# A change to a kernel

A Trainium2 kernel in raw Bass. Each change is traced through the code before it is run; then its result is given, and at the end why.

## The reference

~~~python
import numpy as np
import jax
import jax.numpy as jnp
def _softmax(x, axis=-1):
    return jax.nn.softmax(x, axis=axis)
def _gelu(x):
    return jax.nn.gelu(x, approximate=True)
def _silu(x):
    return jax.nn.silu(x)
def _sigmoid(x):
    return jax.nn.sigmoid(x)
def _layernorm(x, axis=-1, eps=1e-05):
    m = jnp.mean(x, axis=axis, keepdims=True)
    v = jnp.var(x, axis=axis, keepdims=True)
    return (x - m) / jnp.sqrt(v + eps)
def _scatter_add(tgt, idx, src, axis=0):
    return tgt.at[idx].add(src)
def _segment_sum(src, seg, n):
    return jax.ops.segment_sum(src, seg, n)
kernel_name = 'mk_flamingo_gated_d1_seqx_r4_712323'
def setup_inputs(seed: int=0):
    np.random.seed(seed)
    _w = jnp.asarray
    def _rec_inputs():
        import jax
        import jax.numpy as jnp
        _rk = jax.random.key(seed)
        x = -0.000125 + 0.9999 * jax.random.normal(jax.random.fold_in(_rk, 1), (2, 1024, 256), jnp.float32)
        _lenS = 1024 - jax.random.randint(jax.random.fold_in(_rk, 7), (2,), 0, max(1, 1024 // 4) + 1, jnp.int32)
        _lenS2 = 77 - jax.random.randint(jax.random.fold_in(_rk, 8), (2,), 0, max(1, 77 // 4) + 1, jnp.int32)
        _ctx_1024P = jax.random.normal(jax.random.fold_in(_rk, 11), (2, 16, 256), jnp.float32)
        _ctx_1024c = jax.random.dirichlet(jax.random.fold_in(_rk, 511), 0.3 * jnp.ones((16,), jnp.float32), (2, 77))
        _ctx_1024t = jnp.einsum('bsk,bkd->bsd', _ctx_1024c, _ctx_1024P)
        _ctx_1024t = _ctx_1024t * jax.lax.rsqrt(jnp.mean(jnp.square(_ctx_1024t)) + 1e-12) * 0.953939
        ctx_1024 = -1.52775e-05 + 0.999936 * (_ctx_1024t + 0.3 * jax.random.normal(jax.random.fold_in(_rk, 611), (2, 77, 256), jnp.float32))
        _validS = jnp.arange(1024)[None, :] < _lenS[:, None]
        _validS2 = jnp.arange(77)[None, :] < _lenS2[:, None]
        _causal = jnp.tril(jnp.ones((1024, 1024), dtype=bool))
        mask_BxS2_bk0 = jnp.logical_not(jnp.broadcast_to(_validS2[:, :], (2, 77)))
        _g = jax.random.normal(jax.random.fold_in(_rk, 9001), (2, 1), jnp.float32)
        _g = jnp.sign(_g) * jnp.maximum(jnp.abs(_g), 1.0) + (_g == 0) * 1.0
        g_xattn = _g[0]
        g_ffn = _g[1]
        return (x, ctx_1024, mask_BxS2_bk0, g_xattn, g_ffn)
    x, ctx_1024, mask_BxS2_bk0, g_xattn, g_ffn = _rec_inputs()
    def _L0_xattn_setup():
        import jax, jax.numpy as jnp
        import numpy as np
        B, L1, L2, H = (16, 512, 512, 256)
        key = jax.random.key(seed)
        kx, ky, km, kw, kb = jax.random.split(key, 5)
        x = jax.random.normal(kx, (B, L1, H), dtype=jnp.float32)
        y = jax.random.normal(ky, (B, L2, H), dtype=jnp.float32)
        y_mask = jax.random.randint(km, (B, L2), 0, 8) == 0
        stdv = 1.0 / np.sqrt(H)
        W = jax.random.uniform(kw, (H, H), minval=-stdv, maxval=stdv, dtype=jnp.float32)
        b = jax.random.uniform(kb, (H,), minval=-stdv, maxval=stdv, dtype=jnp.float32)
        return {'x': x, 'y': y, 'y_mask': y_mask, 'W': W, 'b': b}
    _L0_xattn_all = _L0_xattn_setup()
    _L0_xattn_in = {k: v for k, v in _L0_xattn_all.items() if k in ('W', 'b')}
    del _L0_xattn_all
    def _L0_ffn_setup():
        import jax, jax.numpy as jnp
        import numpy as np
        E = 8
        TOPK = 2
        H = 256
        I = 256
        ISH = I * 2
        B, S = (2, 256)
        key = jax.random.key(seed)
        ks = jax.random.split(key, 7)
        s = 0.02
        return {'hidden_states': jax.random.normal(ks[0], (B, S, H), jnp.float32), 'w_router': jax.random.normal(ks[1], (H, E), jnp.float32) * s, 'fc1_w': jax.random.normal(ks[2], (E, H, 2 * I), jnp.float32) * s, 'fc2_w': jax.random.normal(ks[3], (E, I, H), jnp.float32) * s, 'gate_w': jax.random.normal(ks[4], (H, ISH), jnp.float32) * s, 'up_w': jax.random.normal(ks[5], (H, ISH), jnp.float32) * s, 'down_w': jax.random.normal(ks[6], (ISH, H), jnp.float32) * s}
    _L0_ffn_all = _L0_ffn_setup()
    _L0_ffn_in = {k: v for k, v in _L0_ffn_all.items() if k in ('w_router', 'fc1_w', 'fc2_w', 'gate_w', 'up_w', 'down_w')}
    del _L0_ffn_all
    return {'x': x, 'ctx_1024': ctx_1024, 'mask_BxS2_bk0': mask_BxS2_bk0, 'g_xattn': g_xattn, 'g_ffn': g_ffn, 'L0_xattn_W': _L0_xattn_in['W'], 'L0_xattn_b': _L0_xattn_in['b'], 'L0_ffn_w_router': _L0_ffn_in['w_router'], 'L0_ffn_fc1_w': _L0_ffn_in['fc1_w'], 'L0_ffn_fc2_w': _L0_ffn_in['fc2_w'], 'L0_ffn_gate_w': _L0_ffn_in['gate_w'], 'L0_ffn_up_w': _L0_ffn_in['up_w'], 'L0_ffn_down_w': _L0_ffn_in['down_w']}
def reference(x, ctx_1024, mask_BxS2_bk0, g_xattn, g_ffn, L0_xattn_W, L0_xattn_b, L0_ffn_w_router, L0_ffn_fc1_w, L0_ffn_fc2_w, L0_ffn_gate_w, L0_ffn_up_w, L0_ffn_down_w):
    import jax
    import jax.numpy as jnp
    def _L0_xattn_ref(x, y, y_mask, W, b):
        import jax, jax.numpy as jnp
        import numpy as np
        B, L1, L2, H = (16, 512, 512, 256)
        x_proj = jax.nn.relu(jnp.einsum('bih,oh->bio', x, W) + b)
        y_proj = jax.nn.relu(jnp.einsum('bjh,oh->bjo', y, W) + b)
        scores = jnp.einsum('bih,bjh->bij', x_proj, y_proj)
        scores = jnp.where(y_mask[:, None, :], -jnp.inf, scores)
        alpha = jax.nn.softmax(scores, axis=-1)
        matched_seq = jnp.einsum('bij,bjh->bih', alpha, y)
        return matched_seq
    def _L0_ffn_ref(hidden_states, w_router, fc1_w, fc2_w, gate_w, up_w, down_w):
        import jax, jax.numpy as jnp
        import numpy as np
        E = 8
        TOPK = 2
        H = 256
        I = 256
        ISH = I * 2
        B, S = (2, 256)
        orig_shape = hidden_states.shape
        x = hidden_states.reshape(-1, orig_shape[-1])
        logits = x @ w_router
        top_logits, top_idx = jax.lax.top_k(logits, TOPK)
        scores = jax.nn.softmax(top_logits, axis=-1)
        flat_idx = top_idx.reshape(-1)
        sorted_idx = jnp.argsort(flat_idx)
        permuted = x[sorted_idx // TOPK]
        eid = flat_idx[sorted_idx]
        out_perm = jnp.zeros((permuted.shape[0], orig_shape[-1]), x.dtype)
        for e in range(E):
            m = (eid == e).astype(x.dtype)[:, None]
            h1 = permuted * m @ fc1_w[e]
            proj, gate = jnp.split(h1, 2, axis=-1)
            out_perm = out_perm + jax.nn.silu(proj) * gate @ fc2_w[e]
        unperm = jnp.zeros_like(out_perm).at[sorted_idx].set(out_perm)
        moe_out = (unperm.reshape(-1, TOPK, orig_shape[-1]) * scores[:, :, None]).sum(axis=1)
        moe_out = moe_out.reshape(orig_shape)
        shared = jax.nn.silu(hidden_states @ gate_w) * (hidden_states @ up_w) @ down_w
        return moe_out + shared
    x = x + jnp.tanh(g_xattn[0]) * _L0_xattn_ref(_layernorm(x, axis=-1), ctx_1024, mask_BxS2_bk0, L0_xattn_W, L0_xattn_b)
    x = x + jnp.tanh(g_ffn[0]) * _L0_ffn_ref(_layernorm(x, axis=-1), L0_ffn_w_router, L0_ffn_fc1_w, L0_ffn_fc2_w, L0_ffn_gate_w, L0_ffn_up_w, L0_ffn_down_w)
    return x
_drawn_inputs = setup_inputs
def setup_inputs(seed=0):
    import zlib
    import numpy as np
    out = dict(_drawn_inputs(seed))
    spreads = {}
    factors = {'L0_ffn_w_router': 7.616,
     'L0_ffn_fc1_w': 6.574,
     'L0_ffn_fc2_w': 6.602,
     'L0_ffn_gate_w': 3.303,
     'L0_ffn_up_w': 3.307,
     'L0_ffn_down_w': 3.268}
    for name, (base, spread) in spreads.items():
        noise = np.random.default_rng([zlib.crc32(name.encode()), seed]).standard_normal(out[name].shape)
        drawn = base * np.exp(spread * noise) if base else spread * noise
        out[name] = jnp.asarray(drawn.astype(out[name].dtype))
    for name, factor in factors.items():
        out[name] = (out[name] * factor).astype(out[name].dtype)
    return out
~~~

## The kernel

This version passes the check below. Parts that the changes do not touch are left out, as marked.

~~~python
import concourse.bass as bass
from concourse import mybir
from contextlib import ExitStack
# ... lines 4 to 9 stand in the diff
ACT = mybir.ActivationFunctionType
X = mybir.AxisListType.X
P = 128
B, S, D = 2, 1024, 256
# ... lines 14 to 16 left out
TOK = B * S
NT = TOK // P
TB = S // P
NG = 8
GT = NT // NG
GN = GT * P
K = D // P
FC = F // P
NS = 4
SN = TOK // NS
ST = SN // P
UNITS = NS * FC
# ... lines 29 to 34 stand in the diff
EPS = 1e-5
SCH = 6
WCH = 3 * E
CHUNKS = SCH + WCH
SLOTS = 4
LOADS = 8
SMALL = 2 + K + K * E
NH = 2
HT = NT // NH
IN_A = 7
HELD = 2
U0 = UNITS - HELD
MID = tuple(IN_A + 2 * i for i in range(5))
LAST = tuple(range(CHUNKS - 3, CHUNKS))
LATER = {3: 1, 4: 1, 5: 1, 6: 1, 7: 1, 8: 1, 9: 2, 10: 2, 11: 2, 12: 3}
# ... lines 50 to 55 stand in the diff
    parts_v = parts.rearrange("(k g p t) d -> k g p t d", k=2, g=NS, t=ST)
    with ExitStack() as ctx:
        here = [16640]
        def at_byte(name, shape, dt, byte):
            return nc.alloc_sbuf_tensor_at(name, shape, dt, offset=byte)
        def sb(name, shape, dt=F32):
            n = 1
            for d in shape[1:]:
                n *= d
            n *= 2 if dt is BF16 else 1 if dt is U8 else 4
            h = at_byte(name, shape, dt, here[0])
            here[0] += (n + 31) // 32 * 32
            return h
        def sem(name):
            return ctx.enter_context(nc.semaphore(name))
        ew_hi_at = here[0]
        ew_hi = sb("ew_hi", [P, WCH, 512], F32R)
        ew_lo_at = here[0]
        ew_lo = sb("ew_lo", [P, WCH, 512], F32R)
        sw_at = here[0]
        sw_hi = sb("sw_hi", [P, SCH, 512], F32R)
# ... lines 77 to 83 stand in the diff
        ht_lo = sb("ht_lo", [P, K, TOK], F32R)
        act = sb("act", [P, 2, 512])
        act_hi_at = here[0]
        act_hi = sb("act_hi", [P, 2, 512], F32R)
        act_lo_at = here[0]
        act_lo = sb("act_lo", [P, 2, 512], F32R)
        sw_raw = at_byte("sw_raw", [P, SCH, 512], F32, sw_at + SCH * 2048)
        ew_raw = at_byte("ew_raw", [P, WCH, 512], F32, ew_lo_at)
        a1 = ew_hi_at + 12 * 2048
        xn = [at_byte(f"xn{i}", [P, GT, D], F32, a1 + 2048 * i) for i in range(2)]
        xt_hi = [at_byte(f"xt_hi{i}", [P, K, GN], F32R, a1 + 4096 + 2048 * i) for i in range(2)]
        xt_lo = [at_byte(f"xt_lo{i}", [P, K, GN], F32R, act_lo_at + 2048 * i) for i in range(2)]
        xp = [at_byte(f"xp{i}", [P, K, GN], F32, a1 + 8192 + 2048 * i) for i in range(2)]
        wt = at_byte("wt", [P, K, D], F32, a1 + 12288)
        wt_hi = at_byte("wt_hi", [P, K, D], F32R, act_hi_at)
        wt_lo = at_byte("wt_lo", [P, K, D], F32R, act_hi_at + 2048)
# ... lines 100 to 119 left out
        m_xt_hi = at_byte("m_xt_hi", [P, 2, D], F32R, ht_hi_at)
        m_xt_lo = at_byte("m_xt_lo", [P, 2, D], F32R, ht_hi_at + 2048)
# ... lines 122 to 124 left out
        ident = sb("ident", [P, P])
        ones = sb("ones", [P, P], BF16)
        before = sb("before", [P, P], BF16)
# ... lines 128 to 132 left out
        tgh = sb("tgh", [P, 2])
# ... lines 134 to 144 left out
        nb2 = sb("nb2", [P, NT])
        s_max = sb("s_max", [P, NT])
        s_sum = sb("s_sum", [P, NT])
        s_inv = sb("s_inv", [P, NT])
        pick = sb("pick", [P, NT, E], BF16)
        mx = sb("mx", [P, 2, NT])
        idx = sb("idx", [P, 2, NT])
        wsm = sb("wsm", [P, 4, NT])
# ... lines 153 to 165 left out
        t_exp = sb("t_exp", [P, N_TILES])
        t_expm = sb("t_expm", [P, N_TILES])
        t_w = sb("t_w", [P, N_TILES], I32)
        t_off = sb("t_off", [P, N_TILES], I32)
        t_offf = sb("t_offf", [P, N_TILES])
        dst_tmp = sb("dst_tmp", [P, N_TILES])
        dst = sb("dst", [P, N_TILES], I32)
        w_t = sb("w_t", [P, N_TILES])
        pad_rows = sb("pad_rows", [P, ROW])
        assert here[0] <= 229376, here[0]
        bank = [ctx.enter_context(nc.psum_tensor(f"bank{i}", [P, 512], F32)) for i in range(8)]
# ... lines 177 to 194 stand in the diff
        def after(eng, name, value):
            if not (isinstance(value, int) and value <= 0):
                eng.wait_ge(s[name], value)
# ... lines 198 to 201 left out
        def at(t3, i):
            return t3[:, bass.ds(i, 1), :].rearrange("p a d -> p (a d)")
# ... lines 204 to 221 left out
        def _(sp):
            def load_x(g):
                b, t = g // (NG // B), GT * (g % (NG // B))
                sp.dma_start(acc[:, GT * g:GT * g + GT, :], x_v[b, :, t:t + GT, :]).then_inc(x_in[g], 16)
            sp.dma_start(acc[0:P // 2, 0:GT, :], x_v[0, 0:P // 2, 0:GT, :]).then_inc(x_in[0], 16)
            load_x(1)
            sp.dma_start(sm[:], small).then_inc(small_in, 16)
            sp.dma_start(mrow[:], mask).then_inc(mask_in, 16)
            sp.wait_ge(x_in[0], 32)
            for g in range(2, NG):
                load_x(g)
            for i in range(0, CHUNKS, 2):
                c = ORDER[i]
                to = sw_raw[:, c:c + 2, :] if c < SCH else ew_raw[:, c - SCH:c - SCH + 2, :]
                sp.dma_start(to, chunks[c:c + 2].rearrange("c p n -> p c n")).then_inc(chunk_in[i // 2], 16)
            after(sp, "const_r", 6)
            sp.dma_start(rows[PAD_ROW:PAD_ROW + P, :], pad_rows[:]).then_inc(s["pads"], 16)
            after(sp, "tb", 2)
            for e in range(E):
# ... lines 241 to 253 stand in the diff
                     for p in range(SLOTS)]
                for p in range(SLOTS):
                    sp.wait_ge(part_out[p], n[p])
                for g in range(NS):
                    if g >= 2:
                        sp.wait_ge(landed[g - 2], 16)
                    sp.dma_start(buf[:, ST * g:ST * g + ST, :], parts_v[part, g])\
                        .then_inc(landed[g], 16)
            for g in range(NS - 1):
                after(sp, "done", g + 1)
                b, t = g // (NS // B), ST * (g % (NS // B))
                sp.dma_start(out_v[b, :, t:t + ST, :], acc[:, ST * g:ST * g + ST, :]).then_inc(s["outs"], 16)
            after(sp, "dn_added", TOK // P)
            sp.dma_start(out_v[B - 1, :, TB - 2:TB, :], acc[:, NT - 2:NT, :]).then_inc(s["outs"], 16)
            for p in range(SLOTS):
                sp.wait_ge(part_out[p], 16 * ((N_TILES + SLOTS - 1 - p) // SLOTS))
            after(sp, "outs", 16 * (NS + 1))
        @block.gpsimd
        def _(pool):
            pool.memset(ident[:], 0.0).then_inc(s["const_i"], 1)
            pool.memset(half[:], -0.5).then_inc(s["const_m"], 1)
            pool.wait_ge(s["const_i"], 1)
            pool.affine_select(out=ident[:], in_=ident[:], compare_op=ALU.not_equal, fill=1.0, base=0,
                               pattern=[[-1, P]], channel_multiplier=1).then_inc(s["const_i"], 1)
            pool.wait_ge(s["const_m"], 1)
            pre = {"1": 0, "2": 0}
            def rstd(which, sl, ve, mv, nm, rs):
                n = sl.stop - sl.start
                pool.tensor_scalar(ve[:, sl], mv[:, sl, 1], EPS, None, ALU.add).then_inc(s["pre" + which], 1)
                pool.tensor_scalar(nm[:, sl], mv[:, sl, 0], -1.0, None, ALU.mult).then_inc(s["pre" + which], 1)
# ... lines 284 to 289 left out
            def norm_first(g):
                after(pool, "rstd1", g + 1)
                after(pool, "xt_ps", g - 1)
                for j in range(GT):
                    i = GT * g + j
                    pool.tensor_scalar(xn[g % 2][:, j, :], acc[:, i, :], nm1[:, i:i + 1], rs1[:, i:i + 1],
                                       ALU.add, ALU.mult).then_inc(s["xn_ready"], 1)
            def rstd_second(g):
                pool.wait_ge(s["mean2"], g + 1)
                sl = slice(GT * g, GT * g + GT)
                rstd("2", sl, ve2, mv2, nm2, rs2).then_inc(s["pow2"], 1)
                pool.wait_ge(s["pow2"], g + 1)
                pool.tensor_tensor(out=nb2[:, sl], in0=nm2[:, sl], in1=rs2[:, sl], op=ALU.mult).then_inc(s["rstd2"], 1)
# ... lines 303 to 312 left out
            def constants():
                pool.wait_ge(s["const_c"], 1)
                pool.affine_select(out=before[:], in_=ones[:], compare_op=ALU.is_gt, fill=0.0, base=0,
                                   pattern=[[1, P]], channel_multiplier=-1).then_inc(s["const_c"], 1)
                for t_, step_, n_, base_, by_row in ((e_m8, 1, E, -E, 0), (e_reg, REGION, E, 0, 0),
                                                     (tix, 1, N_TILES, 0, 0), (e9, 1, E + 1, 0, 0),
# ... lines 319 to 346 stand in the diff
                    ).then_inc(s["scattered"], 16)
            done = 0
            for t in range(NG):
                if t + 2 < NG:
                    norm_first(t + 2)
                if 0 <= t - 2:
# ... lines 353 to 389 left out
        def _(a):
            a.dma_start(acc[P // 2:P, 0:GT, :], x_v[0, P // 2:P, 0:GT, :]).then_inc(x_in[0], 16)
# ... lines 392 to 394 left out
            def hi(out_, in_, name):
                return a.activation(out_, in_, ACT.Identity).then_inc(s[name], 1)
# ... lines 397 to 401 left out
                    after(a, "tiles_known", 3)
# ... lines 403 to 408 left out
            def cut_context():
                a.wait_ge(y_in, 16)
                after(a, "tanh_g", 1)
                a.activation(y_hi[:], y_raw[:], ACT.Identity, scale=tg[0:J, 0:1]).then_inc(s["y_h"], 1)
# ... lines 413 to 421 left out
            def project_relu(g):
                after(a, "sc_ps", g - 1)
                for o in range(K):
                    after(a, "xp_ps", K * g + o + 1)
                    a.activation(xp[g % 2][:, o, :], BP[o][:, 0:GN], ACT.Relu, bias=bcol[:, o:o + 1])\
                        .then_inc(s["xp"], 1)
            def softmax_exp(g):
                after(a, "sc_max", g + 1)
                for j in range(GT):
                    i = GT * g + j
                    a.activation(s_in[g % 2][:, j, :], s_in[g % 2][:, j, :], ACT.Exp, bias=s_max[:, i:i + 1],
                                 accum_out=s_sum[:, i:i + 1]).then_inc(s["sc_exp"], 1)
            def copy_eT(g):
                after(a, "eT_ps", g + 1)
                after(a, "mt_ps", g - 1)
                hi(eT_hi[g % 2][:], bank[3][0:J, 0:GN], "eT_h")
            def norm_second(g):
# ... lines 439 to 446 stand in the diff
            def silu(n):
                after(a, "gate_ps", n + 1)
                after(a, "act_l", n - 1)
                a.activation(act[:, n % 2, :], GU[n % 2][0][:], ACT.Silu).then_inc(s["sil"], 1)
            def silu_hi(n):
                after(a, "prod", n + 1)
                after(a, "dn_ps", n - 1)
                hi(act_hi[:, n % 2, :], act[:, n % 2, :], "act_h")
            def weight_tanh(h):
                sl = slice(HT * h, HT * h + HT)
                after(a, "wts", 3 * (h + 1))
                a.activation(wsm[:, 3, sl], wsm[:, 2, sl], ACT.Tanh).then_inc(s["w_tanh"], 1)
# ... lines 459 to 478 left out
                for i in range(done, done + chunks_at(t)):
                    cut_hi(i)
                done += chunks_at(t)
# ... lines 482 to 491 stand in the diff
            turn_h(NG - 2)
            silu_hi(1)
            norm_second(NG - 1)
# ... lines 495 to 500 stand in the diff
                    weight_tanh(1)
                silu(n)
                more = 3 if n < 6 else 2
                for j in range(i, i + more):
# ... lines 505 to 514 stand in the diff
                a.activation(act[:, p, 0:I], M_H[p][:, 0:I], ACT.Silu).then_inc(s["m_sil"], 1)
            def m_a(t, p):
                after(a, "aT_ps", t + 1)
                after(a, "y2_ps", t - 1)
                hi(act_hi[:, p, 0:I], M_A[:, 0:I], "aT_h")
            def m_y(t, p):
                after(a, "y2_ps", t + 1)
                after(a, "w_f", t + 1)
                if t >= SLOTS:
                    a.wait_ge(part_out[t % SLOTS], 16 * (t // SLOTS))
# ... lines 525 to 532 stand in the diff
            m_x(2, 0)
            m_silu(1, 1)
            after(a, "dn_ps", U0)
            m_a(0, 0)
            m_x(3, 1)
            for t in range(2, N_TILES):
                m_silu(t, t % 2)
                m_a(t - 1, 1 - t % 2)
                if t + 2 < N_TILES:
                    m_x(t + 2, t % 2)
                m_y(t - 2, t % 2)
            m_a(N_TILES - 1, (N_TILES - 1) % 2)
            for t in (N_TILES - 2, N_TILES - 1):
                m_y(t, t % 2)
            after(a, "aT_ps", N_TILES)
# ... lines 548 to 553 left out
            a.dma_start(out_v[B - 1, :, TB - ST:TB - 2, :], acc[:, NT - ST:NT - 2, :]).then_inc(s["outs"], 16)
        @block.vector
        def _(v):
            TT, TS, STT = v.tensor_tensor, v.tensor_scalar, v.scalar_tensor_tensor
            def lo(out_, in_, hi_, name):
                return TT(out_, in_, hi_.bitcast(F32), ALU.subtract).then_inc(s[name], 1)
            def stats_first(g):
                v.wait_ge(x_in[g], 16 if g else 32)
                for j in range(GT):
                    v.bn_stats(st1[:, GT * g + j, :], acc[:, GT * g + j, :]).then_inc(s["stats1"], 1)
# ... lines 564 to 567 left out
            def softmax_in(g):
                after(v, "sc_ps", g + 1)
                after(v, "eT_ps", g - 1)
                TT(s_in[g % 2][:], bank[2][:, 0:GT * J].rearrange("p (t j) -> p t j", t=GT),
                   bc_mid(mbias[:, batch_of(g), :], GT), ALU.add).then_inc(s["sc_in"], 1)
                after(v, "sc_in", g + 1)
                v.tensor_reduce(s_max[:, GT * g:GT * g + GT], s_in[g % 2][:], X, ALU.max, negate=True)\
                    .then_inc(s["sc_max"], 1)
            def softmax_out(g):
                sl = slice(GT * g, GT * g + GT)
                after(v, "sc_exp", GT * (g + 1))
                v.reciprocal(s_inv[:, sl], s_sum[:, sl]).then_inc(s["s_inv"], 1)
            def residual(g):
                after(v, "mt_ps", g + 1)
                after(v, "s_inv", g + 1)
                for j in range(GT):
                    i = GT * g + j
                    STT(out=acc[:, i, :], in0=bank[4][:, j * D:j * D + D], scalar=s_inv[:, i:i + 1], in1=acc[:, i, :],
                        op0=ALU.mult, op1=ALU.add).then_inc(s["resid"], 1)
            def stats_second(g):
                for j in range(GT):
                    after(v, "resid", GT * g + j + 1)
                    v.bn_stats(st2[:, GT * g + j, :], acc[:, GT * g + j, :]).then_inc(s["stats2"], 1)
# ... lines 591 to 593 left out
                ins.then_inc(s["mean2"], 1)
# ... lines 595 to 601 left out
            def turn_h(g):
                after(v, "ht_h", g + 1)
                sl = slice(g * GN, (g + 1) * GN)
                lo(ht_lo[:, :, sl], bank[5][:].rearrange("p (k n) -> p k n", k=K), ht_hi[:, :, sl], "ht_l")
            def product(n):
                after(v, "sil", n + 1)
                after(v, "up_ps", n + 1)
                if n // FC < NS - 1:
                    TT(act[:, n % 2, :], act[:, n % 2, :], GU[n % 2][1][:], ALU.mult).then_inc(s["prod"], 1)
                else:
                    STT(out=act[:, n % 2, :], in0=act[:, n % 2, :], scalar=tg[:, 1:2], in1=GU[n % 2][1][:],
                        op0=ALU.mult, op1=ALU.mult).then_inc(s["prod"], 1)
            def product_lo(n):
                after(v, "act_h", n + 1)
                after(v, "dn_ps", n - 1)
                lo(act_lo[:, n % 2, :], act[:, n % 2, :], act_hi[:, n % 2, :], "act_l")
            def add_down(g):
                after(v, "dn_ps", FC * g + FC if g < NS - 1 else 0)
                for j in range(ST):
                    i = ST * g + j
                    down_ = BD[g][j // 2][:, (j % 2) * D:(j % 2) * D + D]
                    if g < NS - 1:
                        STT(out=acc[:, i, :], in0=down_, scalar=tg[:, 1:2], in1=acc[:, i, :],
                            op0=ALU.mult, op1=ALU.add).then_inc(s["dn_added"], 1)
                    else:
                        after(v, "last_ps", j // 2 + 1)
                        TT(acc[:, i, :], acc[:, i, :], down_, ALU.add).then_inc(s["dn_added"], 1)
            v.wait_ge(x_in[0], 32)
            for j in range(GT):
                v.bn_stats(st1[:, j, :], acc[:, j, :]).then_inc(s["stats1"], 1)
# ... lines 632 to 634 left out
                TS(ve1[:, j:j + 1], mv1[:, j, 1:2], EPS, None, ALU.add).then_inc(s["var_first"], 1)
# ... lines 636 to 647 left out
            TS(mbias[:], mrow[:], -BIG, None, ALU.mult).then_inc(s["mask_b"], 1)
# ... lines 649 to 651 left out
            TS(tgh[:, 0:1], tg[:, 1:2], 0.5, None, ALU.mult).then_inc(s["tg_half"], 1)
            TS(tgh[:, 1:2], tg[:, 1:2], -1.0 / TOK, None, ALU.mult).then_inc(s["tg_half"], 1)
# ... lines 654 to 663 left out
            def top(h, k):
                sl = slice(HT * h, HT * h + HT)
                then(v.tensor_reduce(mx[:, k, sl], lg[:], X, ALU.max))
                then(TT(qa[:], lg[:], bc_last(mx[:, k, sl], E), ALU.is_equal))
                then(TT(qa[:], qa[:], bc_mid(e_m8[:], HT), ALU.mult))
                then(v.tensor_reduce(idx[:, k, sl], qa[:], X, ALU.min))
                then(TT(oh[:, k], bc_mid(e_m8[:], HT), bc_last(idx[:, k, sl], E), ALU.is_equal))
            def first_choice(h):
                after(v, "lg_read", h + 1)
                then(TT(lg[:], lgx[:, :, 0:E], lgx[:, :, E:2 * E], ALU.add))
                top(h, 0)
            def second_choice(h):
                sl = slice(HT * h, HT * h + HT)
                then(STT(out=lg[:], in0=oh[:, 0], scalar=-BIG, in1=lg[:], op0=ALU.mult, op1=ALU.add))
                top(h, 1)
                TT(pick[:, sl, :], oh[:, 0], oh[:, 1], ALU.add).then_inc(s["picked"], 1)
            def weigh(h):
                sl = slice(HT * h, HT * h + HT)
# ... lines 682 to 688 stand in the diff
            def slots(h, ps):
                after(v, "rank_ps", h + 1)
                rk = ps[:, 0:HT * E].rearrange("p (t e) -> p t e", e=E)
                TT(place[:], rk, bc_mid(e_reg[:], HT), ALU.add).then_inc(s["placed"], 1)
                after(v, "placed", h + 1)
                then(TT(q[:].rearrange("p k t e -> p k (t e)"), oh[:].rearrange("p k t e -> p k (t e)"),
                        bc_mid(place[:].rearrange("p t e -> p (t e)"), 2), ALU.mult))
                then(v.tensor_reduce(slotf[:], q[:], X, ALU.add))
# ... lines 697 to 705 left out
            for t in range(1, NG):
# ... lines 707 to 713 left out
                if t == 1:
                    after(v, "y_h", 1)
                    STT(out=y_lo[:], in0=y_raw[:], scalar=tg[0:J, 0:1], in1=y_hi[:].bitcast(F32), op0=ALU.mult,
                        op1=ALU.subtract).then_inc(s["y_l"], 1)
# ... lines 718 to 765 left out
            v.tensor_copy(cnt[:], bank[5][:, HT * E:(HT + 1) * E]).then_inc(s["tb"], 1)
# ... lines 767 to 782 left out
            for k in range(2):
                TS(turns_f[:, k, :], down3[:], cum[:, 3, E - 2 + k:E - 1 + k], None, ALU.add).then_inc(s["tb"], 1)
# ... lines 785 to 789 left out
            TS(turns_n[:], turns_i[:], 2, 4, ALU.arith_shift_right, ALU.logical_shift_left).then_inc(s["tiles_known"], 1)
            then(TT(cmp9[:, :, 0:E], bc_mid(cum[:, 3, :], N_TILES), bc_last(tix[:], E), ALU.is_le), "tb")
            then(v.tensor_reduce(t_exp[:], cmp9[:, :, 0:E], X, ALU.add), "tb")
            TS(t_w[:], t_exp[:], float(E - 1), None, ALU.min).then_inc(s["tiles_known"], 1)
            TS(t_expm[:], t_exp[:], -float(E), None, ALU.add).then_inc(s["t_expm"], 1)
            then(TT(cum[:, 4, :], cum[:, 3, :], cum[:, 0, :], ALU.subtract), "tb")
            product(7)
            then(STT(out=cum[:, 2, :], in0=cum[:, 4, :], scalar=-float(P), in1=e_reg[:], op0=ALU.mult, op1=ALU.add), "tb")
            v.memset(cmp9b[:, :, E], float(PAD_ROW)).then_inc(s["tb"], 1)
            n["tb"] += 1
            then(STT(out=cmp9b[:, :, 0:E], in0=bc_last(tix[:], E), scalar=float(P), in1=bc_mid(cum[:, 2, :], N_TILES),
                     op0=ALU.mult, op1=ALU.add), "tb")
            product_lo(7)
            cut_later(7)
# ... lines 804 to 810 stand in the diff
                    add_down(u // FC - 1)
                cut_later(u)
# ... lines 813 to 829 stand in the diff
            def m_a(t, p):
# ... lines 831 to 838 stand in the diff
            m_x(2, 0)
            add_down(NS - 2)
            m_prod(1, 1)
# ... lines 842 to 845 left out
            for t in range(2, N_TILES):
                m_prod(t, t % 2)
                m_a(t - 1, 1 - t % 2)
                if t + 2 < N_TILES:
                    m_x(t + 2, t % 2)
                    m_dst(t + 2)
            m_a(N_TILES - 1, (N_TILES - 1) % 2)
            def add_low(g):
                sl = slice(ST * g, ST * g + ST)
                v.wait_ge(low_in[g], 16)
                after(v, "dn_added", ST * min(g + 1, NS - 1))
                TT(acc[:, sl, :], acc[:, sl, :], low_buf[:, sl, :], ALU.add).then_inc(s["low_added"], 1)
            def add_high(g):
                sl = slice(ST * g, ST * g + ST)
                v.wait_ge(high_in[g], 16)
                after(v, "low_added", g + 1)
                TT(acc[:, sl, :], acc[:, sl, :], high_buf[:, sl, :], ALU.add).then_inc(s["done"], 1)
# ... lines 863 to 877 left out
        def _(pe):
# ... lines 879 to 897 left out
            def turn_x(g):
# ... lines 899 to 906 left out
                ins.then_inc(s["xt_ps"], 1)
            def project(g):
# ... lines 909 to 911 left out
                for i, (w_, x_) in enumerate(((wt_hi, xt_hi), (wt_lo, xt_hi), (wt_hi, xt_lo))):
                    if i == 2:
                        after(pe, "xt_l", g + 1)
                    for o in range(K):
# ... lines 916 to 918 left out
                        if i == 2:
                            ins.then_inc(s["xp_ps"], 1)
            def scores(g):
# ... lines 922 to 929 left out
                ins.then_inc(s["sc_ps"], 1)
            def turn_e(g):
# ... lines 932 to 935 left out
                ins.then_inc(s["eT_ps"], 1)
            def matched(g):
                after(pe, "y_l", 1)
                after(pe, "eT_l", g + 1)
                after(pe, "resid", GT * g)
                b = batch_of(g)
                for j in range(GT):
                    ins = mm3(bank[4][:, j * D:j * D + D],
                              lambda k: both(eT_hi[g % 2], eT_lo[g % 2], full_, slice(j * P, j * P + P)),
                              lambda k: both(y_hi, y_lo, full_, b, full_), 1)
                ins.then_inc(s["mt_ps"], 1)
            def turn_h(g):
                after(pe, "h_ready", GT * (g + 1))
                after(pe, "yp_r", K)
                after(pe, "ht_l", g)
# ... lines 951 to 957 stand in the diff
                for j in range(GT):
                    i = GT * g + j
                    at_ = i * 2 * E
                    for k in range(K):
                        pe.matmul(bank[6][:, at_:at_ + 2 * E], ht_hi[:, k, i * P:(i + 1) * P], wr[:, k, :],
                                  start=k == 0, stop=False, skip_group_check=True)
                        ins = pe.matmul(bank[6][:, at_:at_ + E], ht_lo[:, k, i * P:(i + 1) * P], wr[:, k, 0:E],
                                        start=False, stop=k == K - 1, skip_group_check=True)
                ins.then_inc(s["lg_ps"], 1)
            def rank_in_tile(h, ps):
                here_ = HT * h
                pe.matmul(ps[:, 0:HT * E], before[:], pick[:, here_:here_ + HT, :].rearrange("p t e -> p (t e)"),
                          start=True, stop=False, skip_group_check=True)
            def rank_past(h, ps, j):
                t0, t1 = max(0, j + 1 - HT * h), HT + 1 if h == NH - 1 else HT
# ... lines 973 to 980 left out
            def shared_in(ps, n, c, name):
                g, f = n // FC, n % FC
                mm3(ps[:], lambda k: both(sw_hi, sw_lo, full_, c + k, slice(f * P, f * P + P)),
                    lambda k: both(ht_hi, ht_lo, full_, k, slice(g * SN, (g + 1) * SN)), K).then_inc(s[name], 1)
# ... lines 985 to 1048 left out
            def add_high():
                pe.wait_ge(high_in[NS - 1], 16)
# ... lines 1051 to 1092 left out
            after(pe, "eT_l", NG)
# ... lines 1094 to 1099 left out
            after(pe, "resid", NT)
# ... lines 1101 to 1103 left out
            turn_h(NG - 1)
            down(1)
            router(NG - 1)
# ... lines 1107 to 1119 stand in the diff
            def weights(e, c, lo_, hi_):
                return tuple(at(w, 3 * e + c)[:, lo_:hi_] for w in (ew_hi, ew_lo))
            def m_up(t, p, e):
                after(pe, "xT_l", t + 1)
                after(pe, "m_prod", t - 1)
                mm3(M_H[p][:], lambda k: both(m_xt_hi, m_xt_lo, full_, p, slice(k * P, k * P + P)),
                    lambda k: weights(e, k, 0, 512), K).then_inc(s["h1_ps"], 1)
            def m_turn_a(t, p):
                after(pe, "m_prod", t + 1)
                after(pe, "aT_l", t)
                for k in range(K):
                    ins = pe.transpose(M_A[:, k * P:(k + 1) * P], act[:, p, k * P:(k + 1) * P], ident[:])
                ins.then_inc(s["aT_ps"], 1)
            def m_down(t, p, e):
                after(pe, "aT_l", t + 1)
                after(pe, "y_sb", t - 1)
                mm3(M_Y[p][:, 0:D], lambda k: both(act_hi, act_lo, full_, p, slice(k * P, k * P + P)),
                    lambda k: weights(e, 2, k * D, k * D + D), K).then_inc(s["y2_ps"], 1)
            after(pe, "slots", NH)
# ... lines 1139 to 1168 stand in the diff
                    e.append(expert_of(t + 1))
                    m_up(t + 1, 1 - p, e[t + 1])
            m_turn_a(N_TILES - 1, (N_TILES - 1) % 2)
            for t in (N_TILES - 2, N_TILES - 1):
                m_down(t, t % 2, e[t])
            after(pe, "aT_l", N_TILES)
            gate_up(U0)
            after(pe, "m_prod", N_TILES)
            gate_up(U0 + 1)
            down(U0)
            down(U0 + 1)
# ... lines 1180 to 1212 left out
~~~

## The check

Each version is built for the chip and then run in the instruction-level simulator with its race detector on. The run must end, and the outputs must be finite and agree with the reference within bounds. A version can fail by a data race, a semaphore race, a deadlock, NaN or inf, wrong values, a read of memory that it has not written, or a refusal by the build. The simulator fills memory that was never written with NaN and refuses most reads of bytes that still belong to an earlier tile. The race detector takes semaphore waits and drains, with what follows from them, as order. Queue order serves between TensorE's matmuls and transposes, except in the row-tile case below; on another engine it does not order a compute instruction's write after an earlier compute instruction's read, whatever the distance. It also counts as data races, when nothing orders them, two engines on one PSUM bank and 32-partition quadrant, reads included; two matmuls from different row tiles of one tiling mode into one bank and quadrant; and two Pool instructions in which different Q7 cores both read or both write the same 16 partitions, the cores being counted from each operand's start partition. A wait on an engine's compute instruction covers its earlier compute instructions. Most reads of SBUF or PSUM bytes last written under another tensor's name are refused, padding included.

## Change 1, to the kernel above

~~~diff
--- before.py
+++ after.py
@@ -4,6 +4,7 @@
 F32 = mybir.dt.float32
 F32R = mybir.dt.float32r
 BF16 = mybir.dt.bfloat16
+U16 = mybir.dt.uint16
 I32 = mybir.dt.int32
 U8 = mybir.dt.uint8
 ALU = mybir.AluOpType
@@ -29,6 +30,7 @@
 REGION = TOK + P
 PAD_ROW = E * REGION
 ROW = D + 4
+F0, F1, F2, F3 = D // 2, D // 2 + 1, ROW - 2, ROW - 1
 N_TILES = (2 * TOK + E * (P - 1)) // P
 NOWHERE = 1.0e6
 BIG = 1.0e30
@@ -50,6 +52,7 @@
 ORDER = list(range(SCH + 8)) + list(range(SCH + 12, CHUNKS)) + list(range(SCH + 8, SCH + 12))
 def build(nc, x, ctx_t, ctx_in, mask, small, W_t, chunks, out):
     rows = nc.dram_tensor("rows", [PAD_ROW + P, ROW], F32).ap()
+    halves = rows.bitcast(U16).rearrange("s (h c) -> (s h) c", h=2)
     parts = nc.dram_tensor("parts", [2 * TOK, D], F32).ap()
     x_v = x.rearrange("b (p t) d -> b p t d", t=TB)
     out_v = out.rearrange("b (p t) d -> b p t d", t=TB)
@@ -77,7 +80,11 @@
         sw_lo = sb("sw_lo", [P, SCH, 512], F32R)
         acc = sb("acc", [P, NT, D])
         hrows_at = here[0]
-        hrows = sb("hrows", [P, NT, ROW])
+        hrows = sb("hrows", [P, NT + GT, ROW])
+        hsplit = hrows[:].rearrange("p i (k c) -> p i k c", k=K)
+        hplane = hrows[:].bitcast(U16).rearrange("p i (h c) -> p i h c", h=2)
+        xt = at_byte("xt", [P, LOADS, K, P], F32, hrows_at)
+        xinfo = at_byte("xinfo", [P, LOADS, 4], F32, hrows_at + LOADS * 1024)
         ht_hi_at = here[0]
         ht_hi = sb("ht_hi", [P, K, TOK], F32R)
         ht_lo_at = here[0]
@@ -177,18 +184,19 @@
         GU = ((bank[0], bank[1]), (bank[2], bank[3]))
         BD = ((bank[4], bank[7]), (bank[5], bank[6]), (bank[4], bank[7]), (bank[5], bank[6]))
         BP = (bank[1], bank[7])
-        M_H, M_Y, M_A, M_X = (bank[2], bank[3]), (bank[4], bank[7]), bank[1], bank[0]
+        M_H, M_Y, M_A = (bank[2], bank[3]), (bank[4], bank[7]), bank[1]
         names = """const_i const_c const_r const_m stats1 mean1 mean_first var_first rstd_first pre1 rstd1 xn_first xn_ready yp_ps yp_r tanh_g tg_half mask_b wr_h wr_l
-            xt_ps xt_h xt_l wt_h wt_l y_h y_l xp_ps xp sc_ps sc_in sc_max sc_exp eT_ps eT_h eT_l mt_ps s_inv resid stats2 mean2 pre2 pow2 rstd2 h_ready
+            xt_ps xt_h xt_l wt_h wt_l y_h y_l xp_ps xp sc_ps sc_in sc_max sc_exp eT_ps eT_h eT_l mt_ps s_inv resid stats2 mean2 pre2 pow2 rstd2 h_ready h_planes
             hT_ps ht_h ht_l lg_ps lg_read rt picked rank_ps placed wts low_expert w_sign w_tanh fields slots t_expm scattered pads tb tiles_known
             chunk_h chunk_lp chunk_lv gate_ps up_ps sil prod act_h act_l dn_ps dn_added
-            xT_ps xT_h xT_l h1_ps m_sil m_prod aT_ps aT_h aT_l y2_ps y_sb dst_t dst_f w_f
+            xT_h xT_l h1_ps m_sil m_prod aT_ps aT_h aT_l y2_ps y_sb dst_t dst_f w_f
             low_added done last_ps outs""".split()
         s = {n: sem(n) for n in names}
         x_in = [sem(f"x_in{g}") for g in range(NG)]
         small_in, wt_in, yT_in, y_in, mask_in = (sem(n) for n in ("small_in", "wt_in", "yT_in", "y_in", "mask_in"))
         chunk_in = [sem(f"chunk_in{i}") for i in range(CHUNKS // 2)]
         tile_in = [sem(f"tile_in{i}") for i in range(LOADS)]
+        info_in = [sem(f"info_in{i}") for i in range(LOADS)]
         part_out = [sem(f"part_out{i}") for i in range(SLOTS)]
         low_in = [sem(f"low_in{g}") for g in range(NS)]
         high_in = [sem(f"high_in{g}") for g in range(NS)]
@@ -241,13 +249,17 @@
                 c = sp.value_load(cnti[0:1, 0, e:e + 1], min_val=0, max_val=TOK)
                 sp.dma_start(rows[bass.ds(c + e * REGION, P), :], pad_rows[:]).then_inc(s["pads"], 16)
             after(sp, "pads", 16 * (E + 1))
+            after(sp, "tiles_known", 3)
+            off = [sp.value_load(t_off[0:1, t:t + 1], min_val=0, max_val=2 * PAD_ROW) for t in range(N_TILES)]
             after(sp, "scattered", 16 * 2 * NT)
-            after(sp, "tiles_known", 3)
             for t in range(N_TILES):
-                after(sp, "xT_ps", t - LOADS + 1)
+                i = t % LOADS
+                after(sp, "xT_l", t - LOADS + 1)
                 after(sp, "w_f", t - LOADS + 1)
-                off = sp.value_load(t_off[0:1, t:t + 1], min_val=0, max_val=PAD_ROW)
-                sp.dma_start(hrows[:, t % LOADS, :], rows[bass.ds(off, P), :]).then_inc(tile_in[t % LOADS], 16)
+                sp.dma_start_transpose(xt[:, i].bitcast(U16), halves[bass.ds(off[t], 2 * P), 0:D]).then_inc(tile_in[i], 16)
+                sp.dma_start(xinfo[:, i, :].rearrange("p (h f) -> p h f", h=2),
+                             halves[bass.ds(off[t], 2 * P), D:ROW].bitcast(F32).rearrange("(p h) f -> p h f", h=2))\
+                    .then_inc(info_in[i], 16)
             for part, landed, buf in ((0, low_in, low_buf), (1, high_in, high_buf)):
                 least = (TOK if part == 0 else 2 * TOK) // P // SLOTS
                 n = [sp.value_load(turns_n[0:1, part, p:p + 1], min_val=16 * least, max_val=16 * N_TILES)
@@ -319,28 +331,28 @@
                                                      (down3, -1, SLOTS, SLOTS - 1, 0)):
                     pool.iota(t_[:], pattern=[[step_, n_]], base=base_, channel_multiplier=by_row,
                               allow_small_or_imprecise_dtypes=True).then_inc(s["const_c"], 1)
-                pool.iota(hrows[:, :, D].rearrange("p (g t) -> p g t", g=NS), pattern=[[SN, NS], [1, ST]], base=0,
+                pool.iota(hrows[:, 0:NT, F0].rearrange("p (g t) -> p g t", g=NS), pattern=[[SN, NS], [1, ST]], base=0,
                           channel_multiplier=ST, allow_small_or_imprecise_dtypes=True).then_inc(s["const_r"], 1)
-                pool.memset(pad_rows[:, 0:D], 0.0).then_inc(s["const_r"], 1)
-                pool.memset(pad_rows[:, D:D + 1], NOWHERE).then_inc(s["const_r"], 1)
-                pool.memset(pad_rows[:, D + 1:ROW], 0.0).then_inc(s["const_r"], 3)
+                pool.memset(pad_rows[:, 0:F0], 0.0).then_inc(s["const_r"], 1)
+                pool.memset(pad_rows[:, F0:F1], NOWHERE).then_inc(s["const_r"], 1)
+                pool.memset(pad_rows[:, F1:ROW], 0.0).then_inc(s["const_r"], 3)
             def weight_fields(h):
                 sl = slice(HT * h, HT * h + HT)
                 after(pool, "tg_half", 2)
                 after(pool, "w_tanh", h + 1)
-                pool.tensor_scalar(hrows[:, sl, D + 2], wsm[:, 3, sl], tgh[:, 0:1], tgh[:, 0:1], ALU.mult, ALU.add)\
+                pool.tensor_scalar(hrows[:, sl, F2], wsm[:, 3, sl], tgh[:, 0:1], tgh[:, 0:1], ALU.mult, ALU.add)\
                     .then_inc(s["fields"], 1)
-                pool.tensor_scalar(hrows[:, sl, D + 3], wsm[:, 3, sl], tgh[:, 1:2], None, ALU.mult)\
+                pool.tensor_scalar(hrows[:, sl, F3], wsm[:, 3, sl], tgh[:, 1:2], None, ALU.mult)\
                     .then_inc(s["fields"], 1)
             def scatter(h, n0, n1):
                 if n0 == 0:
-                    after(pool, "h_ready", HT * (h + 1))
                     after(pool, "fields", 2 * (h + 1))
                     after(pool, "low_expert", h + 1)
                     after(pool, "const_r", 6)
                     after(pool, "slots", h + 1)
                 for n in range(n0, n1):
                     k, i = n % 2, n // 2
+                    after(pool, "h_planes", 2 * ((HT * h + i) // GT + 1))
                     pool.indirect_dma_start(
                         out=rows, out_offset=bass.IndirectOffsetOnAxis(ap=slot[:, h, k, i:i + 1], axis=0),
                         in_=hrows[:, HT * h + i, :], in_offset=None, bounds_check=PAD_ROW - 1, oob_is_err=False,
@@ -439,8 +451,17 @@
                 after(a, "rstd2", g + 1)
                 for j in range(GT):
                     i = GT * g + j
-                    a.activation(hrows[:, i, 0:D], acc[:, i, :], ACT.Identity, bias=nb2[:, i:i + 1],
+                    a.activation(hsplit[:, i + GT, :, 0:P], acc[:, i, :].rearrange("p (k c) -> p k c", k=K), ACT.Identity, bias=nb2[:, i:i + 1],
                                  scale=rs2[:, i:i + 1]).then_inc(s["h_ready"], 1)
+            def planes(g):
+                after(a, "h_ready", GT * (g + 1))
+                after(a, "hT_ps", g)
+                after(a, "h_planes", 2 * g)
+                i = GT * g
+                for h in range(2):
+                    a.copy(hplane[:, i:i + GT, h, 0:D].rearrange("p i (k c) -> p i k c", k=K),
+                           hsplit[:, i + GT:i + 2 * GT, :, 0:P].bitcast(U16).rearrange("p i k (c h) -> p i k c h", h=2)[:, :, :, :, h])\
+                        .then_inc(s["h_planes"], 1)
             def turn_h(g):
                 after(a, "hT_ps", g + 1)
                 hi(ht_hi[:, :, g * GN:(g + 1) * GN], bank[5][:].rearrange("p (k n) -> p k n", k=K), "ht_h")
@@ -482,10 +503,14 @@
             norm_second(NG - 3)
             softmax_exp(NG - 1)
             turn_h(NG - 4)
+            planes(0)
             copy_eT(NG - 1)
             weight_tanh(0)
             silu(0)
             turn_h(NG - 3)
+            planes(1)
+            planes(2)
+            planes(3)
             norm_second(NG - 2)
             silu(1)
             silu_hi(0)
@@ -495,6 +520,8 @@
             silu(2)
             turn_h(NG - 1)
             silu_hi(2)
+            planes(4)
+            planes(5)
             i = IN_A
             for n in range(3, U0 - 1):
                 if n == 5:
@@ -505,10 +532,13 @@
                     cut_hi(j)
                 i += more
                 silu_hi(n)
+                if n == 3:
+                    planes(6)
+                    planes(7)
             def m_x(t, p):
-                after(a, "xT_ps", t + 1)
+                a.wait_ge(tile_in[t % LOADS], 16 * (t // LOADS + 1))
                 after(a, "h1_ps", t - 1)
-                hi(m_xt_hi[:, p, :], M_X[:, 0:D], "xT_h")
+                hi(m_xt_hi[:, p, :], xt[:, t % LOADS].rearrange("p k n -> p (k n)"), "xT_h")
             def m_silu(t, p):
                 after(a, "h1_ps", t + 1)
                 after(a, "aT_ps", t - 1)
@@ -525,8 +555,8 @@
                 a.activation(y_out[:, t % SLOTS, :], M_Y[p][:, 0:D], ACT.Identity, scale=w_t[:, t:t + 1])\
                     .then_inc(s["y_sb"], 1)
             silu(U0 - 1)
+            silu_hi(U0 - 1)
             m_x(0, 0)
-            silu_hi(U0 - 1)
             m_x(1, 1)
             after(a, "act_l", U0)
             m_silu(0, 0)
@@ -682,7 +712,7 @@
                 after(v, "picked", h + 1)
                 TT(wsm[:, 0, sl], idx[:, 0, sl], idx[:, 1, sl], ALU.is_lt).then_inc(s["wts"], 1)
                 TT(wsm[:, 1, sl], mx[:, 0, sl], mx[:, 1, sl], ALU.subtract).then_inc(s["wts"], 1)
-                TT(hrows[:, sl, D + 1], idx[:, 0, sl], idx[:, 1, sl], ALU.min).then_inc(s["low_expert"], 1)
+                TT(hrows[:, sl, F1], idx[:, 0, sl], idx[:, 1, sl], ALU.min).then_inc(s["low_expert"], 1)
                 after(v, "wts", 3 * h + 2)
                 STT(out=wsm[:, 2, sl], in0=wsm[:, 0, sl], scalar=-0.5, in1=wsm[:, 1, sl], op0=ALU.add, op1=ALU.mult)\
                     .then_inc(s["wts"], 1)
@@ -804,7 +834,7 @@
             then(TT(cmp9[:], bc_mid(e9[:], N_TILES), bc_last(t_exp[:], E + 1), ALU.is_equal), "tb")
             then(TT(cmp9b[:], cmp9b[:], cmp9[:], ALU.mult), "tb")
             then(v.tensor_reduce(t_offf[:], cmp9b[:], X, ALU.add), "tb")
-            v.tensor_copy(t_off[:], t_offf[:]).then_inc(s["tiles_known"], 1)
+            TS(t_off[:], t_offf[:], 2.0, None, ALU.mult).then_inc(s["tiles_known"], 1)
             for u in range(8, U0 - 1):
                 product(u)
                 if u % FC == 1:
@@ -813,17 +843,17 @@
                 product_lo(u)
             def m_x(t, p):
                 after(v, "xT_h", t + 1)
-                lo(m_xt_lo[:, p, :], M_X[:, 0:D], m_xt_hi[:, p, :], "xT_l")
+                lo(m_xt_lo[:, p, :], xt[:, t % LOADS].rearrange("p k n -> p (k n)"), m_xt_hi[:, p, :], "xT_l")
             def m_dst(t):
                 i = t % LOADS
-                v.wait_ge(tile_in[i], 16 * (t // LOADS + 1))
+                v.wait_ge(info_in[i], 16 * (t // LOADS + 1))
                 after(v, "t_expm", 1)
-                TS(dst_tmp[:, t:t + 1], hrows[:, i, D + 1:D + 2], t_expm[:, t:t + 1], float(TOK),
+                TS(dst_tmp[:, t:t + 1], xinfo[:, i, 1:2], t_expm[:, t:t + 1], float(TOK),
                    ALU.not_equal, ALU.mult).then_inc(s["dst_t"], 1)
                 after(v, "dst_t", t + 1)
-                TT(dst[:, t:t + 1], dst_tmp[:, t:t + 1], hrows[:, i, D:D + 1], ALU.add).then_inc(s["dst_f"], 1)
-                STT(out=w_t[:, t:t + 1], in0=dst_tmp[:, t:t + 1], scalar=hrows[:, i, D + 3:D + 4],
-                    in1=hrows[:, i, D + 2:D + 3], op0=ALU.mult, op1=ALU.add).then_inc(s["w_f"], 1)
+                TT(dst[:, t:t + 1], dst_tmp[:, t:t + 1], xinfo[:, i, 0:1], ALU.add).then_inc(s["dst_f"], 1)
+                STT(out=w_t[:, t:t + 1], in0=dst_tmp[:, t:t + 1], scalar=xinfo[:, i, 3:4],
+                    in1=xinfo[:, i, 2:3], op0=ALU.mult, op1=ALU.add).then_inc(s["w_f"], 1)
             def m_prod(t, p):
                 after(v, "m_sil", t + 1)
                 TT(act[:, p, 0:I], act[:, p, 0:I], M_H[p][:, I:2 * I], ALU.mult).then_inc(s["m_prod"], 1)
@@ -831,8 +861,8 @@
                 after(v, "aT_h", t + 1)
                 lo(act_lo[:, p, 0:I], M_A[:, 0:I], act_hi[:, p, 0:I], "aT_l")
             product(U0 - 1)
+            product_lo(U0 - 1)
             m_x(0, 0)
-            product_lo(U0 - 1)
             m_x(1, 1)
             m_dst(0)
             m_prod(0, 0)
@@ -951,7 +981,7 @@
                 for k in range(K):
                     for j in range(GT):
                         ins = pe.transpose(bank[5][:, k * GN + j * P:k * GN + j * P + P],
-                                           hrows[:, GT * g + j, k * P:(k + 1) * P], ident[:])
+                                           hsplit[:, GT * g + GT + j, k, 0:P], ident[:])
                 ins.then_inc(s["hT_ps"], 1)
             def router(g):
                 after(pe, "ht_l", g + 1)
@@ -1107,13 +1137,6 @@
             gate_up(3)
             for n in range(4, U0 - 1):
                 gate_up_down(n, n - 2)
-            def m_turn_x(t, p):
-                i = t % LOADS
-                pe.wait_ge(tile_in[i], 16 * (t // LOADS + 1))
-                after(pe, "xT_l", t)
-                for k in range(K):
-                    ins = pe.transpose(M_X[:, k * P:(k + 1) * P], hrows[:, i, k * P:(k + 1) * P], ident[:])
-                ins.then_inc(s["xT_ps"], 1)
             def expert_of(t):
                 return nc.values_load(t_w[0:1, bass.ds(t, 1)], engines=(mybir.EngineType.PE,), min_val=0,
                                       max_val=E - 1, skip_runtime_bounds_check_because="t_w is held to 0..E-1")
@@ -1139,30 +1162,23 @@
             after(pe, "tb", 1)
             gate_up(U0 - 1)
             down(U0 - 3)
-            after(pe, "sil", U0 - 1)
-            m_turn_x(0, 0)
             down(U0 - 2)
-            m_turn_x(1, 1)
             after(pe, "chunk_lp", IN_A + len(MID + LAST))
             after(pe, "chunk_lv", CHUNKS - IN_A - len(MID + LAST))
             after(pe, "sil", U0)
             after(pe, "tiles_known", 3)
             e = [expert_of(0)]
             m_up(0, 0, e[0])
-            m_turn_x(2, 0)
             down(U0 - 1)
             after(pe, "prod", U0)
             e.append(expert_of(1))
             m_up(1, 1, e[1])
-            m_turn_x(3, 1)
             m_turn_a(0, 0)
             e.append(expert_of(2))
             m_up(2, 0, e[2])
             after(pe, "dn_added", ST * 3)
             for t in range(2, N_TILES):
                 p = t % 2
-                if t + 2 < N_TILES:
-                    m_turn_x(t + 2, p)
                 m_turn_a(t - 1, 1 - p)
                 m_down(t - 2, p, e[t - 2])
                 if t + 1 < N_TILES:
~~~

### Trace

1. Hunks in order.
- `U16` and the constants `F0, F1, F2, F3` = 128, 129, 258, 259 (`ROW` = 260) are added.
- `halves` is the DRAM tensor `rows` seen as two 260-element u16 rows per slot.
- `hrows` grows to 18 rows. `hsplit` and `hplane` are views of it, and `xt` and `xinfo` are placed at `hrows_at`.
- `M_X` and `xT_ps` go; `h_planes` and 8 `info_in` come.
- SP hoists 39 offset loads, then issues a transposing DMA and a small info DMA per tile.
- Pool fields move to F0..F3, and `scatter` waits on `h_planes`.
- ACT: `norm_second` writes row i+2, `planes(g)` is new, and `m_x` reads `xt`.
- DVE: `low_expert` goes to F1, `t_off` is doubled, and `m_x` and `m_dst` read `xt` and `xinfo`.
- PE: `turn_h` reads `hsplit`, and `m_turn_x` with its waits is gone.

2. Does the row format agree on both sides? A row is 520 u16. Half 0 is u16 0..259: 256 plane values, then floats 128 and 129. Half 1 is u16 260..519: 256 values in floats 130..257, then floats 258 and 259. These are F0, F1 and F2, F3. `xinfo` takes `D:ROW` of each half, so its columns 0..3 are token, low expert, base weight and delta weight. `m_dst` reads 1, 0, 3, 2 in the old roles of D+1, D, D+3, D+2.

3. Is `planes` exact? Source: rows i+2 and i+3, floats 130k..130k+127, as u16 `(c h)`, picking h. Destination: half h, position 128k+c. ScalarE computes in fp32, which holds every integer to 65535, so u16 to u16 keeps the bits. Each side is partition plus at most three free dims, in SBUF. The destination covers floats 0..127 and 130..257, so field writes by Pool and DVE touch other bytes.

4. Overlap inside `hrows`. `planes(g)` writes rows 2g and 2g+1; for g ≥ 1 these hold group g-1's raw floats. Their readers are the PE transposes of g-1 and the copies of `planes(g-1)`. The first is held by `after(a, "hT_ps", g)`, since group g-1 raises it to g; the second by `after(a, "h_planes", 2 * g)`. g=0 has no raw data in rows 0 and 1. g=3 writes rows 6, 7 and reads 8, 9, with hT_ps ≥ 3. g=7 writes 14, 15 and reads 16, 17. The two copies of one group write disjoint halves. Its own input is covered by `after(a, "h_ready", GT * (g + 1))`. All 18 rows are in bounds.

5. Does the scatter read finished rows? For h=1, i=7 it waits 2*(15//2+1) = 16, all planes. For h=0, i=0 it waits 2. The other fields keep their waits. `const_r` still totals 1+1+1+3 = 6.

6. Could the new Pool wait close a cycle? `planes(1..3)` stand after `silu(0)` and `turn_h(5)`, and before `norm_second(6)`. For h=1, `fields` already needs `weight_tanh(1)` at n == 5, later than `planes(7)` at n == 3, so nothing stricter arises. For h=0 the wait is stricter than before; Pool's order of scatter against `rstd_second` and chunk cuts is left out. The printed ACT waits there are gate_ps 1 and hT_ps 6, whose `h_ready` inputs are already issued. No cycle is visible.

7. Does the DMA transpose give the right floats? Input is [256, 256] u16 and row 2j+h is half h of slot j. Column 128k+p goes to partition p, block k, position 2j+h. Read as fp32, `xt[p, i, k, j]` is feature 128k+p of slot j, low half first. That equals the removed PE transposes' layout. The Trainium skill asks for a 2-byte type, an SBUF destination, HWDGE, 32-byte alignment and a multiple of 16. SP issues it; 16640 and every `sb` size are multiples of 32, and slots step by 1024. Only SP issues printed transposes, so two streams do not meet. Whether the builder takes the 3-D output and the bitcast after a register slice is not shown; the shapes and strides (260 u16 to 130 fp32) divide evenly.

8. Offsets. `TS(t_off, ..., 2.0)` gives at most 2*17408 = 34816, the `max_val`; adding 256 rows reaches 35072 = 2*(17408+128), the end of `halves`. `tiles_known` 3 now precedes the loads. All 39 offsets are held at once on SP. The same number of loads existed before, but register pressure is a build risk that no printed line measures.

9. Aliasing of `xt`: 8*1024 + 8*16 = 8320 bytes, exactly eight old rows. The first write follows `scattered` = 512, which follows all planes. Raw rows 2..7 were read by PE under hT_ps, waited by later planes. The old tile loads used these same 8320 bytes. Names: `xt` is filled by the transpose and `xinfo` by its DMA before any read. Whether left-out lines hold other users of `hrows_at` is not shown.

10. Slot reuse. Load t=8 waits xT_l ≥ 1 and w_f ≥ 1. `xT_l` follows `xT_h`, so the ACT read is covered; `w_f` is DVE's last `xinfo` reader for that tile. ACT waits tile_in[0] ≥ 16 for t=0 and 32 for t=8; t=38 uses slot 6 at 80. `info_in` counts alike, each with one DMA in flight, so no wait can be met by mixed increments.

11. With `xT_ps` gone, is `m_x(0,0)` safe over `ht_hi`? `m_xt_hi` and `m_xt_lo` cover 4096 bytes, k=0 tokens 0..1023. ACT has passed `silu(13)`, waiting gate_ps 14, so PE's reads by units 0..7 and its earlier router matmuls are finished. Units 13..15 read tokens 1536 and up. For t=2, h1_ps ≥ 1 implies `m_up(0)` is done, and that had waited xT_l 1, so DVE's read is done as well.

12. The dropped wait `sil` U0-1 guarded bank 0 for `m_turn_x`. `m_up(0)` writes bank 2 behind sil 14, and `m_up(1)` writes bank 3 behind prod 14. The late `gate_up(U0)` takes bank 0, read last by `silu(12)`, and bank 1 after aT_l 39. These close.

13. Liveness of the tail. ACT runs silu(13), silu_hi(13), m_x(0), m_x(1), m_silu(0). DVE runs product(13), product_lo(13), m_x(0), m_x(1). `silu_hi(13)` needs dn_ps 12, which `down(11)` gives before PE blocks on `xT_l`. In the loop, `m_up(t+1)` needs m_x(t+1), issued one trip earlier on both engines.

14. Space and semaphores. `hrows` grows 2080 bytes. Printed large buffers reach 219680 with the base, leaving 9696 for smalls whose list is partly left out, so the total cannot be formed. Semaphores come to about 150 of the 256 on the core, of which some are reserved.

15. Weighing: no order, value or liveness fault was found. The residual risks are at the build: space, SP registers and the transpose operand form. The riskiest new access is `planes(g)` overwriting group g-1's raw rows, closed by `after(a, "hT_ps", g)` with `after(a, "h_planes", 2 * g)`. The forecast is a pass.

Verdict before the run: it passes the check (chance of passing: 73 in 100).

### Result

The version produced NaN or inf.

~~~text
NonfiniteError: hrows_54 has 57 nan elements, 0.17127403846153846%
~~~

## Trying a fix

The message says 57 elements of `hrows` are NaN, 0.17127 % of what was looked at. That makes 33280 = 128 * 260, one row `hrows[:, HT * h + i, :]`, the float32 source of `indirect_dma_start` in `scatter`. The two `a.copy` calls of `planes` now pack two u16 halves of neighbouring features into each word. In half 0 both are low mantissa bits, so about one word in 256 has an all-ones exponent: 16384 / 256 = 64, near 57. The bits are right; the float32 reading of them is not. The repair has to move the row as integers on both sides, so that nothing is cast. A 32-bit integer view keeps row length and slot index. The transposing load already uses u16, and the `xinfo` load carries only real floats; neither needs mending.

~~~diff
--- before.py
+++ after.py
@@ -355,6 +355,6 @@
                     after(pool, "h_planes", 2 * ((HT * h + i) // GT + 1))
                     pool.indirect_dma_start(
-                        out=rows, out_offset=bass.IndirectOffsetOnAxis(ap=slot[:, h, k, i:i + 1], axis=0),
-                        in_=hrows[:, HT * h + i, :], in_offset=None, bounds_check=PAD_ROW - 1, oob_is_err=False,
+                        out=rows.bitcast(I32), out_offset=bass.IndirectOffsetOnAxis(ap=slot[:, h, k, i:i + 1], axis=0),
+                        in_=hrows[:, HT * h + i, :].bitcast(I32), in_offset=None, bounds_check=PAD_ROW - 1, oob_is_err=False,
                     ).then_inc(s["scattered"], 16)
             done = 0
~~~

With both sides as `I32` the scatter copies the same bytes, an integer has no NaN pattern, and shape [17536, 260], bounds and order stay. No space or semaphore is added. The remaining risk is behind the scatter: the transposing DMA with its three-dimensional output, the `xinfo` view and the early `m_x(0, 0)` may not have run yet. The layout and waits recounted for them hold, so a pass is likelier than not. Chance of passing: 82 in 100.

The patched version passed the check.

The run confirms that the integer views remove the NaN report and that the transposing load behind it gives agreeing outputs; the patched version was not run on a chip. The scatter carries the same bytes to the same slots, so the patch only quiets the check. It gives up no overlap and no part of the change. U16 views of the same two operands, as `halves` takes of `rows`, would be another place.

## Why change 1 failed

The rule comes from the message: values that a DMA copies as F32 have to be finite, even when they are only being moved. Before the change each scattered row held whole finite floats, so its F32 type was true. The Trainium skill's page "DMA: Bandwidth & Descriptors" describes a plain copy as memcpy, with a cast only where the dtypes differ or the destination is float32r. Here both sides were F32, so by that page a chip would move the bits unchanged (not run).

The trace in hindsight. Step 3 argued that the copy "keeps the bits" and step 5 asked only whether the scatter reads finished rows. Neither asked under which dtype the repacked words are read next. It was assumed that a move is indifferent to what its F32 words spell.

The printed lines were enough to see the risk: `rows` is `F32`, `in_=hrows[:, HT * h + i, :]` is F32, and `hplane[:, i:i + GT, h, 0:D]` packs two low halves into each word. The check lists NaN or inf among the ways to fail. Counting all-ones exponents in random bits gives dozens in each scatter of 128 rows, so once a move's operands are checked too, failure was near certain.

Step 15 was therefore wrong to find no value fault and to place the residual risks at the build. It then ranked the overlap of `planes(g)` with raw rows as the riskiest access. That overlap is ordered as step 4 says. The counts in steps 2, 8, 9 and 10 hold on recount, as does the 219680 bytes of step 14. The failing version was itself built and reached the simulator, so the build risks of steps 7, 8 and 14 did not materialise, and the patched version passed with the layout of step 7.

To carry over. When a change splits or repacks floats into integer halves, follow the repacked bytes to every later read, DMAs included, and check the dtype of the view it reads through: a copy typed F32 exposes random bit patterns to a finite-value check even though the bytes are right.
